# A change to a kernel

A Trainium2 kernel in raw Bass. Each change is traced through the code before it is run; then its result is given, and at the end why.

## The inputs

From the reference program:

~~~python
kernel_name = 'mk_lm_tower_d2_tok_ids512_r4_344c06'
~~~

The reference program's inputs, by name, type and shape:

~~~text
x: int32 [32, 256]
L0_tok_emb_table: float32 [8001, 128]
L0_tok_pos_emb: float32 [1024, 128]
L0_tok_conv_w: float32 [4, 128, 1, 7]
L0_tok_conv_b: float32 [4, 128]
L0_tok_ln_g: float32 [4, 128]
L0_tok_ln_b: float32 [4, 128]
L0_tok_w1: float32 [4, 128, 256]
L0_tok_b1: float32 [4, 256]
L0_tok_grn_w: float32 [4, 256]
L0_tok_grn_b: float32 [4, 256]
L0_tok_w2: float32 [4, 256, 128]
L0_tok_b2: float32 [4, 128]
L0_attn_ln_w: float32 [128]
L0_attn_ln_b: float32 [128]
L0_attn_W_in: float32 [128, 128]
L0_attn_conv_w: float32 [64, 64, 5]
L0_attn_conv_b: float32 [64]
L0_attn_nu_log: float32 [64]
L0_attn_theta_log: float32 [64]
L0_attn_gamma_log: float32 [64]
L0_attn_B_re: float32 [64, 64]
L0_attn_B_im: float32 [64, 64]
L0_attn_C_re: float32 [64, 64]
L0_attn_C_im: float32 [64, 64]
L0_attn_W_out: float32 [128, 64]
L0_attn_b_out: float32 [128]
L0_ffn_gate_w: float32 [128, 16]
L0_ffn_w1: float32 [16, 128, 512]
L0_ffn_b1: float32 [16, 512]
L0_ffn_w2: float32 [16, 512, 128]
L0_ffn_b2: float32 [16, 128]
L0_ffn_sw1: float32 [128, 512]
L0_ffn_sb1: float32 [512]
L0_ffn_sw2: float32 [512, 128]
L0_ffn_sb2: float32 [128]
L1_attn_w_qkv: float32 [128, 384]
L1_attn_b_qkv: float32 [384]
L1_attn_w_dconv: float32 [8, 1, 9, 1]
L1_attn_w_proj: float32 [128, 128]
L1_attn_b_proj: float32 [128]
L1_ffn_Wr: float32 [128, 8]
L1_ffn_br: float32 [8]
L1_ffn_W1: float32 [8, 128, 512]
L1_ffn_b1: float32 [8, 512]
L1_ffn_W2: float32 [8, 512, 128]
L1_ffn_b2: float32 [8, 128]
~~~

## The kernel

This version passes the check below. Parts that the changes do not touch are left out, as marked.

~~~python
from contextlib import ExitStack
import concourse.bass as bass
from concourse import mybir
F32 = mybir.dt.float32
BF16 = mybir.dt.bfloat16
I32 = mybir.dt.int32
ALU = mybir.AluOpType
ACT = mybir.ActivationFunctionType
AX = mybir.AxisListType.X
P = 128
C = 128
T = 8192
SEQ = 256
UNIT = 1024
NU = T // UNIT
UB = UNIT // SEQ
UT = UNIT // P
NT = T // P
L = 4
KC = 7
VOCAB_ROWS = 8001
class Stage:
    def __init__(self, nc, tag):
        self.nc, self.tag, self.ctx, self.sems = nc, tag, ExitStack(), []
    def __enter__(self):
        self.ctx.__enter__()
        return self
    def __exit__(self, *a):
        self.ctx.__exit__(*a)
        if self.sems and a[0] is None:
            self.nc.clear_and_free_semaphores(self.sems)
            self.nc.all_engine_barrier()
    def sb(self, name, shape, dt=F32):
        return self.ctx.enter_context(self.nc.sbuf_tensor(f"{self.tag}_{name}", shape, dt))
    def pb(self, name, shape, dt=F32):
        return self.ctx.enter_context(self.nc.psum_tensor(f"{self.tag}_{name}", shape, dt))
    def sem(self, name):
        self.sems.append(self.nc.alloc_semaphore(f"{self.tag}_{name}"))
        return self.sems[-1]
    def sem2(self, name):
        return [self.sem(f"{name}{u}") for u in range(2)]
    def block(self):
        return self.ctx.enter_context(self.nc.Block())
def bc(ap, at, n):
    pat = [list(x) for x in ap.ap]
    pat.insert(at, [0, n])
    return bass.AP(tensor=ap.tensor, offset=ap.offset, ap=pat)
def wait_alone(eng, sem, value, tick):
    eng.wait_ge(sem, value)
    eng.sem_inc(tick, 1)
# ... lines 51 to 55 left out
        def _(pool):
            pool.memset(k["ident"][:, :], 0.0)
            pool.memset(k["mean"][:, :], 1.0 / C)
            pool.memset(k["ones"][:, :], 1.0)
            pool.memset(k["nhalf"][:, :], -0.5)
            pool.memset(k["half"][:, :], 0.5)
            pool.memset(k["half_mean"][:, :], 0.5 / C)
            pool.drain()
            pool.affine_select(out=k["ident"][:, :], in_=k["ident"][:, :], compare_op=ALU.not_equal, fill=1.0,
                               base=0, pattern=[[-1, P]], channel_multiplier=1)
            pool.drain()
            pool.tensor_tensor(k["cent"][:, :], k["ident"][:, :], k["mean"][:, :], ALU.subtract)
def token_embedding(nc, k, x, emb, pos, hT):
    with Stage(nc, "emb") as s:
# ... lines 70 to 84 left out
        def _(sp):
            sp.dma_start(ids[:, :], x.rearrange("a (b p) -> (a b) p", p=P)).then_inc(s_in, 16)
            sp.dma_start(posr[:, :, :], pos[0:SEQ, :].rearrange("(a p) c -> p a c", p=P)).then_inc(s_in, 16)
        @block.vector
        def _(dve):
# ... lines 90 to 95 left out
            with dve.Fori(0, NU // 2) as j:
                for u in range(2):
                    dve.wait_ge(s_ps[u], j + 1)
                    dst = hT[:, bass.ds(j * 2 * UNIT + u * UNIT, UNIT)].rearrange("p (b t) -> p b t", t=SEQ)
                    dve.tensor_tensor(dst, ps[:, u, :].rearrange("p (b t) -> p b t", t=SEQ),
                                      bc(posT[:, :], 1, UB), ALU.add).then_inc(s_hT[u], 1)
        @block.gpsimd
        def _(pool):
            pool.wait_ge(s_idx, 1)
            with pool.Fori(0, NU // 2) as j:
                for u in range(2):
                    pool.wait_ge(s_free[u], j + 1)
                    pool.tensor_copy(idc[:, u, :], idx[:, bass.ds(j * 2 * UT + u * UT, UT)])
                    pool.drain()
                    for t in range(UT):
                        pool.indirect_dma_start(rows[:, u, t, :], None, emb,
                                                bass.IndirectOffsetOnAxis(ap=idc[:, u, t:t + 1], axis=0))\
                            .then_inc(s_rows[u], 16)
# ... lines 114 to 130 left out
def block_weights(nc, k, w, d):
    with Stage(nc, "bwt") as s:
# ... lines 133 to 143 left out
        NIN = 10
        @block.sync
        def _(sp):
# ... lines 147 to 157 left out
            ):
                sp.dma_start(dst, src, allow_slow_non_contiguous=True).then_inc(s_in, 16)
        @block.vector
        def _(dve):
            dve.wait_ge(s_in, 16 * NIN)
            dve.memset(w["cw"][:, L, :], 0.0)
            dve.memset(w["cb"][:, L:L + 1], 0.0)
            dve.tensor_tensor(w1g[:, :, :], w1r[:, :, :], bc(lg[:, :], 2, 2 * C), ALU.mult).then_inc(s_g, 1)
            dve.wait_ge(s_mm, 1)
            dve.tensor_copy(w["w1"][:, :, :], ps_w[:, :, :])
            dve.tensor_tensor(w["b1"][:, :, :], b1[:, :, :],
                              ps_b[:, 0:2 * L].rearrange("p (l h) -> p l h", h=2), ALU.add)
            dve.tensor_tensor(w["b2"][:, :], b2[:, :], ps_b[:, 2 * L:3 * L], ALU.add)
        @block.tensor
        def _(pe):
            pe.wait_ge(s_in, 16 * NIN)
            pe.wait_ge(s_g, 1)
            for l in range(L):
                pe.matmul(ps_w[:, l, :], k["cent"][:, :], w1g[:, l, :], start=True, stop=True)
                for h in range(2):
                    pe.matmul(ps_b[:, 2 * l + h:2 * l + h + 1], w1r[:, l, h * C:(h + 1) * C], lb[:, l:l + 1],
                              start=True, stop=True)
                for h in range(2):
                    last = pe.matmul(ps_b[:, 2 * L + l:2 * L + l + 1], w["w2"][:, l, h, :], gb[:, l, h:h + 1],
                                     start=(h == 0), stop=(h == 1))
            last.then_inc(s_mm, 1)
def convnext_blocks(nc, k, w, hT, table, ybuf2):
    NALL = L * NU
    LAG = 3
    NP = NU // 2
    with Stage(nc, "cnx") as s:
        y = s.sb("y", [P, 2, UNIT])
        ysq = s.sb("ysq", [P, 2, UNIT])
        yn = s.sb("yn", [P, 2, UNIT])
        gl = s.sb("gl", [P, 2, 2, UNIT])
        junk = s.sb("junk", [P, 2, UB, SEQ], BF16)
        w1c = s.sb("w1c", [P, 2 * C])
        w2s = s.sb("w2s", [P, 2, 2, UB, C])
        out = s.sb("out", [P, 2, UNIT])
        st = s.sb("st", [P, 2, 2 * UT])
        rs = s.sb("rs", [P, 2, UT])
        ss = s.sb("ss", [P, 2, 2, UB])
        g = s.sb("g", [P, 2, 2, UB])
        gm = s.sb("gm", [P, 2, UB])
        gs = s.sb("gs", [P, 2, 2, UB])
        ps_wide = s.pb("pswide", [P, UNIT])
        ps_inv = s.pb("psinv", [P, UNIT])
        ps_out = s.pb("psout", [P, UNIT])
        ps_st = s.pb("psst", [P, 512])
        ps_gm = s.pb("psgm", [P, 512])
        S = {n: s.sem(n) for n in ("mid", "conv", "sq", "stat", "stc", "rs", "inv", "norm", "w1", "gelu", "ss", "g",
                                   "gm", "sc", "w2s", "w2", "out", "wl")}
        s_tick = s.sem("tick")
        CE = CAP1 // P
        empty = s.sb("empty", [P, CE, ROW1])
        num = s.sb("num", [P, CE], I32)
        s_empty, s_fill = s.sem("empty"), s.sem("fill")
        block = s.block()
        mid = KC // 2
        def seqs(ap):
            return ap.rearrange("p (b t) -> p b t", t=SEQ)
        class Item:
            def __init__(self, j, u, lag):
                self.v = (u - lag) & 1
                q = j + (u - lag) // 2
                self.n = q * 2 + self.v
                self.there = not isinstance(j, int) or 0 <= self.n < NALL
                if self.there:
                    self.l = q // NP
                    self.col = (q & (NP - 1)) * (2 * UNIT) + self.v * UNIT
            def unit(self):
                return hT[:, self.col:self.col + UNIT] if isinstance(self.col, int) else hT[:, bass.ds(self.col, UNIT)]
        def one(ap, i):
            return ap[:, i:i + 1] if isinstance(i, int) else ap[:, bass.ds(i, 1)]
        def steps(eng, step):
            fill = (LAG + 1) // 2
            for j in range(fill):
                step(j, 0)
                step(j, 1)
            with eng.Fori(fill, NALL // 2) as j:
                step(j, 0)
                step(j, 1)
            for n in range(NALL, NALL + LAG):
                step(n // 2, n % 2)
        @block.sync
        def _(sp):
            sp.wait_ge(s_empty, 1)
            for e in range(E1):
                sp.dma_start(table[e * CAP1:(e + 1) * CAP1, :].rearrange("(t p) c -> p t c", p=P), empty[:, :, :])\
                    .then_inc(s_fill, 16)
            sp.dma_start(ybuf2[T:T + CAP1, :].rearrange("(t p) c -> p t c", p=P), empty[:, :, 0:C]).then_inc(s_fill, 16)
            sp.wait_ge(s_fill, 16 * (E1 + 1))
        @block.vector
        def _(dve):
            def taps(i, some):
                src, dst = seqs(i.unit()), seqs(y[:, i.v, :])
                for t in some:
                    o = t - mid
                    a, b = max(0, -o), SEQ - max(0, o)
                    last = dve.scalar_tensor_tensor(dst[:, :, a:b], src[:, :, a + o:b + o],
                                                    w["cw"][:, i.l, t:t + 1], dst[:, :, a:b], ALU.mult, ALU.add)
                    if t < KC - 1:
                        dve.drain()
                return last
            def step(j, u):
                this, norm, last = Item(j, u, 0), Item(j, u, 1), Item(j, u, 3)
                if last.there:
                    v = last.v
                    dve.wait_ge(S["gm"], last.n + 1)
                    dve.tensor_scalar(gm[:, v, :], ps_gm[:, v * UB:(v + 1) * UB], 1e-6, None, ALU.add)
                    dve.drain()
                    dve.reciprocal(gm[:, v, :], gm[:, v, :])
                    dve.drain()
                    dve.tensor_tensor(gs[:, v, :, :], g[:, v, :, :], bc(gm[:, v, :], 1, 2), ALU.mult)
                    dve.drain()
                    for h in range(2):
                        scaled = dve.tensor_scalar(gs[:, v, h, :], gs[:, v, h, :], w["gw"][:, last.l, h:h + 1], 1.0,
                                                   ALU.mult, ALU.add)
                    scaled.then_inc(S["sc"], 1)
                if this.there:
                    dve.wait_ge(S["mid"], this.n + 1)
                    taps(this, [t for t in range(KC) if t != mid]).then_inc(S["conv"], 1)
                if norm.there:
                    dve.wait_ge(S["inv"], norm.n + 1)
                    dve.tensor_tensor(yn[:, norm.v, :], y[:, norm.v, :], ps_inv[:, :], ALU.mult)\
                        .then_inc(S["norm"], 1)
            steps(dve, step)
        @block.scalar
        def _(act):
            def middle(i):
                act.activation(y[:, i.v, :], i.unit(), ACT.Identity, bias=one(w["cb"], i.l),
                               scale=w["cw"][:, i.l, mid:mid + 1]).then_inc(S["mid"], 1)
            def squares(i, h):
                for b in range(UB):
                    last = act.activation(junk[:, h, b, :], gl[:, i.v, h, b * SEQ:(b + 1) * SEQ], ACT.Square,
                                          accum_out=ss[:, i.v, h, b:b + 1])
                return last
            middle(Item(0, 0, 0))
            def step(j, u):
                this, after, wide, small = Item(j, u, 0), Item(j, u, -1), Item(j, u, 1), Item(j, u, 2)
                if this.there:
                    act.wait_ge(S["conv"], this.n + 1)
                    act.activation(ysq[:, this.v, :], y[:, this.v, :], ACT.Square).then_inc(S["sq"], 1)
                if after.there:
                    if wide.there:
                        wait_alone(act, S["norm"], wide.n + 1, s_tick)
                    middle(after)
                if wide.there:
                    wait_alone(act, S["w1"], wide.n * 2 + 1, s_tick)
                    act.activation(gl[:, wide.v, 0, :], ps_wide[:, :], ACT.Gelu, bias=w["b1"][:, wide.l, 0:1])\
                        .then_inc(S["gelu"], 1)
                if this.there:
                    act.wait_ge(S["stat"], this.n + 1)
                    act.activation(st[:, this.v, :], ps_st[:, this.v * 2 * UT:(this.v + 1) * 2 * UT], ACT.Copy)\
                        .then_inc(S["stc"], 1)
                if wide.there:
                    act.drain()
                    squares(wide, 0)
                    wait_alone(act, S["w1"], wide.n * 2 + 2, s_tick)
                    act.activation(gl[:, wide.v, 1, :], ps_wide[:, :], ACT.Gelu, bias=w["b1"][:, wide.l, 1:2])\
                        .then_inc(S["gelu"], 1)
                    act.drain()
                    squares(wide, 1).then_inc(S["ss"], 1)
                if small.there:
                    wait_alone(act, S["w2"], small.n + 1, s_tick)
                    act.activation(out[:, small.v, :], ps_out[:, :], ACT.Identity, bias=one(w["b2"], small.l))\
                        .then_inc(S["out"], 1)
            steps(act, step)
        @block.gpsimd
        def _(pool):
            pool.memset(empty[:, :, :], 0.0)
            pool.iota(num[:, :], pattern=[[P, CE]], base=T, channel_multiplier=1)
            pool.drain()
            pool.tensor_copy(empty[:, :, C], num[:, :]).then_inc(s_empty, 1)
            def step(j, u):
                i = Item(j, u, 2)
                if i.there:
                    wait_alone(pool, S["sc"], i.n + 1, s_tick)
                    for h in range(2):
                        last = pool.tensor_tensor(w2s[:, i.v, h, :, :], bc(w["w2"][:, i.l, h, :], 1, UB),
                                                  bc(gs[:, i.v, h, :], 2, C), ALU.mult)
                    last.then_inc(S["w2s"], 1)
                i = Item(j, u, 0)
                if i.there:
                    pool.wait_ge(S["stc"], i.n + 1)
                    pool.tensor_tensor(rs[:, i.v, :], st[:, i.v, 0:UT], st[:, i.v, 0:UT], ALU.mult)
                    pool.drain()
                    pool.tensor_tensor(rs[:, i.v, :], st[:, i.v, UT:2 * UT], rs[:, i.v, :], ALU.subtract)
                    pool.drain()
                    pool.tensor_scalar(rs[:, i.v, :], rs[:, i.v, :], 0.0, 1e-6, ALU.max, ALU.add)
                    pool.drain()
                    pool.tensor_tensor(rs[:, i.v, :], rs[:, i.v, :], k["nhalf"][:, 0:UT], ALU.pow)\
                        .then_inc(S["rs"], 1)
                    if u == 0:
                        if not isinstance(j, int) or j > 0:
                            wait_alone(pool, S["w1"], i.n * 2, s_tick)
                        pool.tensor_copy(w1c[:, :], w["w1"][:, i.l, :]).then_inc(S["wl"], 1)
                i = Item(j, u, 1)
                if i.there:
                    pool.wait_ge(S["ss"], i.n + 1)
                    pool.tensor_tensor(g[:, i.v, :, :], ss[:, i.v, :, :],
                                       k["half"][:, 0:2 * UB].rearrange("p (a b) -> p a b", a=2), ALU.pow)\
                        .then_inc(S["g"], 1)
                i = Item(j, u, 2)
                if i.there:
                    wait_alone(pool, S["out"], i.n + 1, s_tick)
                    pool.tensor_tensor(i.unit(), i.unit(), out[:, i.v, :], ALU.add)
            steps(pool, step)
        @block.tensor
        def _(pe):
            def widen(i, h):
                for c in range(2):
                    last = pe.matmul(ps_wide[:, c * 512:(c + 1) * 512], w1c[:, h * C:(h + 1) * C],
                                     yn[:, i.v, c * 512:(c + 1) * 512], start=True, stop=True)
                last.then_inc(S["w1"], 1)
            def narrow(i):
                for b in range(UB):
                    for h in range(2):
                        last = pe.matmul(ps_out[:, b * SEQ:(b + 1) * SEQ], w2s[:, i.v, h, b, :],
                                         gl[:, i.v, h, b * SEQ:(b + 1) * SEQ], start=(h == 0), stop=(h == 1))
                last.then_inc(S["w2"], 1)
            def means(i, q, src):
                for t in range(UT):
                    o = i.v * 2 * UT + q * UT + t
                    last = pe.matmul(ps_st[:, o:o + 1], src[:, i.v, t * P:(t + 1) * P], k["mean"][:, 0:1],
                                     start=True, stop=True)
                return last
            def step(j, u):
                this, wide, small = Item(j, u, 0), Item(j, u, 1), Item(j, u, 2)
                if this.there:
                    pe.wait_ge(S["conv"], this.n + 1)
                    means(this, 0, y)
                if small.there:
                    pe.wait_ge(S["g"], small.n + 1)
                    for h in range(2):
                        last = pe.matmul(ps_gm[:, small.v * UB:(small.v + 1) * UB], k["half_mean"][:, :],
                                         g[:, small.v, h, :], start=(h == 0), stop=(h == 1))
                    last.then_inc(S["gm"], 1)
                if wide.there:
                    if u == 1:
                        pe.wait_ge(S["wl"], j + 1)
                    pe.wait_ge(S["norm"], wide.n + 1)
                    if small.there:
                        pe.wait_ge(S["gelu"], wide.n * 2)
                    widen(wide, 0)
                if this.there:
                    pe.wait_ge(S["sq"], this.n + 1)
                    means(this, 1, ysq).then_inc(S["stat"], 1)
                if wide.there:
                    pe.wait_ge(S["gelu"], wide.n * 2 + 1)
                    widen(wide, 1)
                if small.there:
                    pe.wait_ge(S["w2s"], small.n + 1)
                    if Item(j, u, 3).there:
                        pe.wait_ge(S["out"], small.n)
                    narrow(small)
                if this.there:
                    pe.wait_ge(S["rs"], this.n + 1)
                    for t in range(UT):
                        last = pe.matmul(ps_inv[:, t * P:(t + 1) * P], bc(rs[:, this.v, t:t + 1], 1, P)[:, :, 0],
                                         k["ident"][:, :], start=True, stop=True)
                    last.then_inc(S["inv"], 1)
            steps(pe, step)
S_ = 64
KA = 5
E0 = 16
ROW = C + E0
TWO_PI_HI, TWO_PI_LO = 6.28125, 0.0019353071795864769
PI = 3.14159265358979
ROUND = 12582912.0
def lru_weights(nc, k, w, d):
    with Stage(nc, "lwt") as s:
        wi = s.sb("wi", [P, C])
        wit = s.sb("wit", [P, C])
        lnw = s.sb("lnw", [P, 2])
        cw = s.sb("cw", [S_, S_, KA])
        cwt = s.sb("cwt", [S_, KA + 1, S_])
        cb = s.sb("cb", [S_, 1])
# ... lines 436 to 453 left out
        NIN = 21
        @block.sync
        def _(sp):
# ... lines 457 to 468 left out
            ):
                sp.dma_start(dst, src, allow_slow_non_contiguous=True).then_inc(s_in, 16)
        @block.scalar
        def _(act):
            act.wait_ge(s_in, 16 * NIN)
            act.activation(ex[:, :], par[:, :], ACT.Exp).then_inc(s_ex, 1)
            act.drain()
            act.activation(lm[:, :], ex[:, 0:1], ACT.Exp, scale=-1.0).then_inc(s_lm, 1)
            act.wait_ge(s_q, 1)
            act.activation(tr[:, :], ang[:, :], ACT.Sin).then_inc(s_sin, 1)
        @block.vector
        def _(dve):
# ... lines 481 to 494 left out
            for part in (TWO_PI_HI, TWO_PI_LO):
                dve.scalar_tensor_tensor(ang[:, :], q[:, :], -part, ang[:, :], ALU.mult, ALU.add)
                dve.drain()
            dve.tensor_scalar(ang[:, :], ang[:, :], PI, -PI, ALU.min, ALU.max).then_inc(s_q, 1)
            dve.wait_ge(s_lm, 1)
            dve.memset(w["decay"][:, :], 1.0)
# ... lines 501 to 561 left out
def lru_block(nc, k, w, hT, x2T, lg, xrows, ybuf):
    NP = NU // 2
    W = SEQ + 4
    with Stage(nc, "lru") as s:
        hx = s.sb("hx", [P, 2, UNIT])
        hsq = s.sb("hsq", [P, 2, UNIT])
        st = s.sb("st", [P, 2, 2 * UT])
# ... lines 569 to 589 left out
        S = {n: s.sem2(n) for n in names}
        s_pad, s_tick = s.sem("pad"), s.sem("tick")
# ... lines 592 to 594 left out
        def bank(u, n, rows=slice(0, P)):
            return ps[rows, u, n:n + 2, :].rearrange("p a b -> p (a b)")
        @block.sync
        def _(sp):
            with sp.Fori(0, NP) as j:
                for u in range(2):
                    rows = lambda t: t[bass.ds(j * 2 * UNIT + u * UNIT, UNIT), :].rearrange("(t p) c -> p t c", p=P)
                    sp.wait_ge(S["h1"][u], j + 1)
                    sp.dma_start(rows(ybuf), htk[:, u, :, :]).then_inc(S["sy"][u], 16)
                    sp.wait_ge(S["x2"][u], j + 1)
                    sp.dma_start(rows(xrows[:, 0:C]), x2[:, u, :].rearrange("p (t c) -> p t c", c=C))\
                        .then_inc(S["sx"][u], 16)
            for u in range(2):
                sp.wait_ge(S["sy"][u], 16 * NP)
                sp.wait_ge(S["sx"][u], 16 * NP)
        @block.scalar
        def _(act):
            with act.Fori(0, NP) as j:
                for u in range(2):
                    wait_alone(act, S["y"][u], j, s_tick)
                    act.activation(hx[:, u, :], hT[:, bass.ds(j * 2 * UNIT + u * UNIT, UNIT)], ACT.Copy)\
                        .then_inc(S["hx"][u], 1)
                    act.drain()
                    act.activation(hsq[:, u, :], hx[:, u, :], ACT.Square).then_inc(S["sq"][u], 1)
                for u in range(2):
                    act.wait_ge(S["T1"][u], j + 1)
                    act.wait_ge(S["sy"][u], j * 16)
                    act.activation(st[:, u, :], ps[:, u, 2, 0:2 * UT], ACT.Copy).then_inc(S["st"][u], 1)
                    act.activation(flat(htk[:, u, :, :]), bank(u, 0), ACT.Copy).then_inc(S["htk"][u], 1)
                for u in range(2):
                    act.wait_ge(S["Tz"][u], j + 1)
                    act.activation(zT[:, u, :], bank(u, 0), ACT.Copy).then_inc(S["zT"][u], 1)
                for u in range(2):
                    act.wait_ge(S["win"][u], j + 1)
# ... lines 629 to 636 left out
                for u in range(2):
                    act.wait_ge(S["T2"][u], j + 1)
                    act.activation(x2c[:, u, :], bank(u, 2), ACT.Copy).then_inc(S["x2c"][u], 1)
                    act.activation(x2T[:, bass.ds(j * 2 * UNIT + u * UNIT, UNIT)], bank(u, 2), ACT.Copy)\
                        .then_inc(S["x2T"][u], 1)
        @block.gpsimd
        def _(pool):
# ... lines 644 to 648 left out
            with pool.Fori(0, NP) as j:
                for u in range(2):
                    mean, sq = st[:, u, 0:UT], st[:, u, UT:2 * UT]
                    pool.wait_ge(S["st"][u], j + 1)
                    pool.tensor_tensor(va[:, u, :], mean, mean, ALU.mult)
                    pool.drain()
# ... lines 655 to 669 left out
                    pool.drain()
                    pool.tensor_tensor(rz[:, u, :], rz[:, u, :], r1[:, u, :], ALU.mult).then_inc(S["rs"][u], 1)
                for u in range(2):
                    pool.wait_ge(S["x1"][u], j + 1)
# ... lines 674 to 682 left out
                for u in range(2):
                    wait_alone(pool, S["bn"][u], j + 1, s_tick)
                    pool.tensor_scalar(rb[:, u, :], ba[:, u, :, 1], 1e-5, None, ALU.add)
                    pool.drain()
                    pool.tensor_tensor(rb[:, u, :], rb[:, u, :], nh, ALU.pow).then_inc(S["rb"][u], 1)
        @block.vector
        def _(dve):
            with dve.Fori(0, NP) as j:
                for u in range(2):
                    dve.wait_ge(S["rs"][u], j + 1)
                    dve.wait_ge(S["htk"][u], j + 1)
                    for t in range(UT):
# ... lines 695 to 701 left out
                for u in range(2):
# ... lines 703 to 708 left out
                    dve.scalar_tensor_tensor(seqs(tb[S_:P, u, :]), seqs(bank(u, 0, slice(0, S_))), w["bsw"][S_:P, 0:1],
                                             bc(w["sinr"][S_:P, :], 1, UB), ALU.add, ALU.mult).then_inc(S["t"][u], 1)
                for u in range(2):
                    dve.wait_ge(S["u"][u], j + 1)
# ... lines 713 to 745 left out
        def _(pe):
# ... lines 747 to 749 left out
            with pe.Fori(0, NP) as j:
                for u in range(2):
                    pe.wait_ge(S["sq"][u], j + 1)
                    pe.wait_ge(S["x2T"][u], j)
                    pe.wait_ge(S["lgc"][u], j)
# ... lines 755 to 810 left out
H = 512
HT = H // P
CH = 512
CT = CH // P
SEG = P // E0
ST = NT // SEG
def softmax_experts(nc, k, lg, pT, xrows):
    with Stage(nc, "smx") as s:
# ... lines 819 to 824 left out
        def _(dve):
            dve.tensor_reduce(mx[:, :], lg[:, :, :], AX, ALU.max)
            dve.drain()
            dve.tensor_tensor(lg[:, :, :], lg[:, :, :], bc(mx[:, :], 2, E0), ALU.subtract).then_inc(s_sub, 1)
            dve.wait_ge(s_exp, 1)
            dve.tensor_reduce(mx[:, :], lg[:, :, :], AX, ALU.add)
# ... lines 831 to 839 left out
        def _(act):
            act.wait_ge(s_sub, 1)
            act.activation(lg[:, :, :], lg[:, :, :], ACT.Exp).then_inc(s_exp, 1)
        @block.tensor
        def _(pe):
            pe.wait_ge(s_pc, 1)
            for t in range(ST):
                last = pe.transpose(ps[:, t // 4, (t % 4) * P:(t % 4 + 1) * P],
                                    pr[:, t, :, :].rearrange("p s e -> p (s e)"), k["ident"][:, :])
            last.then_inc(s_t, 1)
        @block.sync
        def _(sp):
            sp.wait_ge(s_pr, 1)
            sp.dma_start(xrows[:, C:ROW].rearrange("(t p) e -> p t e", p=P), lg[:, :, :],
                         allow_slow_non_contiguous=True).then_inc(s_x, 16)
            sp.wait_ge(s_x, 16)
def select_and_shared(nc, k, d, x2T, pT, idx, shared):
    with Stage(nc, "sel") as s:
        w1 = s.sb("w1", [P, H])
# ... lines 859 to 891 left out
        psc = s.pb("psc", [P, 512])
        s_in, s_set, s_tick = s.sem("in"), s.sem("set"), s.sem("tick")
# ... lines 894 to 902 left out
        NCH = T // CH
        @block.sync
        def _(sp):
            for dst, src in ((w1[:, :], d["sw1"]), (w2[:, :, :], d["sw2"].rearrange("(k p) c -> p k c", p=P)),
                             (b1[:, :], d["sb1"].rearrange("(k p) -> p k", p=P)), (b2[:, :], bc(d["sb2"], 0, P))):
                sp.dma_start(dst, src, allow_slow_non_contiguous=True).then_inc(s_in, 16)
        @block.gpsimd
        def _(pool):
# ... lines 911 to 934 left out
        def _(act):
            act.wait_ge(s_in, 64)
            with act.Fori(0, NCH // 2) as j:
                for u in range(2):
                    for m in range(HT):
                        act.wait_ge(s_hid[m], 2 * j + u + 1)
                        act.activation(hs[:, u, m, :], psh[:, m, :], ACT.Gelu_apprx_tanh, bias=b1[:, m:m + 1])\
                            .then_inc(s_gel[m], 1)
# ... lines 943 to 1021 left out
        def _(pe):
            pe.wait_ge(s_in, 64)
            pe.wait_ge(s_set, 1)
            with pe.Fori(0, NCH // 2) as j:
                def count(n):
                    pe.wait_ge(s_cnt, n + 1)
                    pe.matmul(psc[:, 0:1], same[:, :], cnt[:, 0:1], start=True, stop=True).then_inc(s_sum, 1)
                for u in range(2):
                    for m in range(HT):
# ... lines 1031 to 1045 left out
            pe.matmul(psc[:, 1:2], same[:, :], cnt[:, 0:1], start=True, stop=True)
            pe.matmul(psc[:, 2:3], lower[:, :], cnt[:, 1:2], start=True, stop=True).then_inc(s_tot, 1)
            pe.wait_ge(s_cs, 1)
            pe.matmul(psc[:, 3:4], lower[:, :], rk[:, T // SEG - 1:T // SEG], start=True, stop=True).then_inc(s_off, 1)
            pe.wait_ge(s_v, 1)
            for t in range(ST):
# ... lines 1052 to 1069 left out
def experts_choice(nc, k, d, idx, xrows, ybuf):
    with Stage(nc, "moe") as s:
        w1 = s.sb("w1", [P, 2, H])
# ... lines 1073 to 1083 left out
        S = {n: s.sem2(n) for n in ("w", "x", "T", "xT", "out", "y", "add", "free")}
        s_hid = [s.sem(f"hid{n}") for n in range(HT)]
        s_gel = [s.sem(f"gel{n}") for n in range(HT)]
        s_tick = s.sem("tick")
        block = s.block()
        NE2 = E0 // 2
        NW = 4
        @block.sync
        def _(sp):
            def load(e, u):
                for dst, src in (
                    (w1[:, u, :], d["w1"][e, :, :].rearrange("a c h -> (a c) h")),
                    (w2[:, u, :, :], d["w2"][e, :, :].rearrange("a (k p) c -> p (a k) c", p=P)),
                    (b1[:, u, :], d["b1"][e, :].rearrange("a (k p) -> p (a k)", p=P)),
                    (b2[:, u, :], bc(d["b2"][e, :], 0, P).rearrange("q a c -> q (a c)")),
                ):
                    sp.dma_start(dst, src, allow_slow_non_contiguous=True).then_inc(S["w"][u], 16)
            for u in range(2):
                load(slice(u, u + 1), u)
# ... lines 1103 to 1107 left out
        def _(pool):
            def gather(u):
                pool.drain()
                for t in range(CT):
                    pool.indirect_dma_start(xg[:, u, t, :], None, xrows,
                                            bass.IndirectOffsetOnAxis(ap=idc[:, u, t:t + 1], axis=0))\
                        .then_inc(S["x"][u], 16)
            def scatter(u):
                for t in range(CT):
                    pool.indirect_dma_start(ybuf, bass.IndirectOffsetOnAxis(ap=idc[:, u, t:t + 1], axis=0),
                                            yo[:, u, t, :], None, compute_op=ALU.add).then_inc(S["add"][u], 16)
# ... lines 1119 to 1121 left out
            with pool.Fori(0, NE2 - 1) as j:
                for u in range(2):
                    pool.wait_ge(S["y"][u], j + 1)
                    wait_alone(pool, S["add"][1 - u], (j + u) * 16 * CT, s_tick)
                    scatter(u)
                    wait_alone(pool, S["add"][u], (j + 1) * 16 * CT, s_tick)
                    pool.tensor_copy(idc[:, u, :], idx[:, bass.ds(2 * j + 2 + u, 1), :].rearrange("p a g -> p (a g)"))
                    gather(u)
# ... lines 1130 to 1135 left out
        def _(act):
            with act.Fori(0, NE2) as j:
                for u in range(2):
                    act.wait_ge(S["w"][u], (j + 1) * 16 * NW)
                    for m in range(HT):
                        act.wait_ge(s_hid[m], 2 * j + u + 1)
                        act.activation(hs[:, u, m, :], psh[:, m, :], ACT.Gelu_apprx_tanh, bias=b1[:, u, m:m + 1])\
                            .then_inc(s_gel[m], 1)
# ... lines 1144 to 1183 left out
NH, HD = 8, C // 8
KD = 9
# ... lines 1186 to 1188 left out
DUMP = E1 * CAP1
def attention_block(nc, k, d, shared, ybuf, x4, lg, ybuf2):
    NP = NU // 2
    W = SEQ + KD - 1
    with Stage(nc, "att") as s:
# ... lines 1194 to 1206 left out
        sq = s.sb("sq", [P, 2, UT, 2 * C])
# ... lines 1208 to 1223 left out
        S = {n: s.sem2(n) for n in names}
        s_in, s_set, s_tick, s_mask = s.sem("in"), s.sem("set"), s.sem("tick"), s.sem("mask")
# ... lines 1226 to 1228 left out
        bank = lambda u, n, m=2: ps[:, u, n:n + m, :].rearrange("p a b -> p (a b)")
        NIN = 9
        @block.sync
        def _(sp):
# ... lines 1233 to 1238 left out
            ):
                sp.dma_start(dst, src, allow_slow_non_contiguous=True).then_inc(s_in, 16)
            with sp.Fori(0, NP) as j:
                for u in range(2):
# ... lines 1243 to 1253 left out
        def _(act):
            act.wait_ge(s_in, 16 * (NIN - 1))
            with act.Fori(0, NP) as j:
                for u in range(2):
                    act.wait_ge(S["Tx"][u], j + 1)
                    act.activation(xT[:, u, :], bank(u, 0), ACT.Copy).then_inc(S["xT"][u], 1)
                for u in range(2):
                    act.wait_ge(S["qk"][u], j + 1)
                    act.activation(sq[:, u, :, :], qk[:, u, :, :], ACT.Square).then_inc(S["sq"][u], 1)
                for u in range(2):
                    act.wait_ge(S["vT"][u], j + 1)
# ... lines 1265 to 1268 left out
                for u in range(2):
                    act.wait_ge(S["Tq"][u], j + 1)
                    act.activation(qT[:, u, :], bank(u, 0), ACT.Copy).then_inc(S["qT"][u], 1)
                act.drain()
                for u in range(2):
                    act.wait_ge(S["o2"][u], j + 1)
                    act.activation(sq[:, u, :, 0:C], on[:, u, :, :], ACT.Square).then_inc(S["osq"][u], 1)
                for u in range(2):
                    act.wait_ge(S["T4"][u], j + 1)
                    act.activation(x4T[:, u, :], bank(u, 2), ACT.Copy).then_inc(S["x4T"][u], 1)
                act.drain()
        @block.gpsimd
        def _(pool):
# ... lines 1282 to 1290 left out
            pool.wait_ge(s_in, 16 * (NIN - 1))
            def rsqrt(dst, src, eps):
                if eps:
                    pool.tensor_scalar(dst, src, eps, None, ALU.add)
                    pool.drain()
                    src = dst
                return src
            nh = k["nhalf"]
            with pool.Fori(0, NP) as j:
                for u in range(2):
                    wait_alone(pool, S["ld"][u], (j + 1) * 16, s_tick)
                    pool.tensor_tensor(ht[:, u, :, :], ht[:, u, :, :],
                                       shared[:, bass.ds(j * 2 * UT + u * UT, UT), :], ALU.add).then_inc(S["h3"][u], 1)
                for u in range(2):
                    wait_alone(pool, S["bn"][u], j + 1, s_tick)
                    rsqrt(rb[:, u, :], ba[:, u, :, 1], 1e-5)
                    pool.tensor_tensor(rb[:, u, :], rb[:, u, :], nh[:, 0:UT], ALU.pow).then_inc(S["rb"][u], 1)
# ... lines 1308 to 1321 left out
                for u in range(2):
                    wait_alone(pool, S["bn2"][u], j + 1, s_tick)
                    rsqrt(rb[:, u, :], ba[:, u, :, 1], 1e-5)
                    pool.tensor_tensor(rb[:, u, :], rb[:, u, :], nh[:, 0:UT], ALU.pow).then_inc(S["rb2"][u], 1)
                for u in range(2):
                    wait_alone(pool, S["x4"][u], j + 1, s_tick)
                    pool.tensor_copy(x4[:, bass.ds(j * 2 * UT + u * UT, UT), 0:C], xa[:, u, :, :])\
                        .then_inc(S["x4c"][u], 1)
        @block.vector
        def _(dve):
            def norm_stats(u, done):
                for t in range(UT):
                    dve.bn_stats(bs[:, u, t, :], ht[:, u, t, :])
                dve.drain()
                for t in range(UT):
                    last = dve.bn_aggr(ba[:, u, t, :], bs[:, u, t, :])
                last.then_inc(done, 1)
            def normalize(u, done):
                for t in range(UT):
                    last = dve.tensor_scalar(xa[:, u, t, :], ht[:, u, t, :], ba[:, u, t, 0:1], rb[:, u, t:t + 1],
                                             ALU.subtract, ALU.mult)
                last.then_inc(done, 1)
# ... lines 1344 to 1346 left out
            with dve.Fori(0, NP) as j:
# ... lines 1348 to 1358 left out
                for u in range(2):
                    dve.wait_ge(S["V"][u], j + 1)
                    dve.tensor_tensor(v[:, u, :, :], bank(u, 0).rearrange("p (t n) -> p t n", n=C),
                                      bc(bq[:, 2 * C:3 * C], 1, UT), ALU.add).then_inc(S["v"][u], 1)
                    dve.wait_ge(S["sq"][u], j + 1)
                    dve.tensor_reduce(rr[:, u, :, :].rearrange("p t h -> p (t h)"), heads(sq[:, u, :, :]), AX,
                                      ALU.add).then_inc(S["ssq"][u], 1)
# ... lines 1366 to 1369 left out
                for u in range(2):
                    dve.wait_ge(S["at"][u], j + 1)
                    dve.tensor_tensor(am[:, u, :, :], bank(u, 2, 1).rearrange("p (b n) -> p b n", n=P),
                                      bc(mask[:, :], 1, UB), ALU.mult).then_inc(S["am"][u], 1)
                for u in range(2):
                    dve.wait_ge(S["vp"][u], j + 1)
# ... lines 1376 to 1419 left out
        def _(pe):
            pe.wait_ge(s_in, 16 * (NIN - 1))
            tile = lambda u, n, t: ps[:, u, n + t // 4, (t % 4) * P:(t % 4 + 1) * P]
            cols = lambda ap, t: ap[:, t * P:(t + 1) * P]
            def transposes(u, n, src, done):
                for t in range(UT):
                    last = pe.transpose(tile(u, n, t), src(t), k["ident"][:, :])
                last.then_inc(done, 1)
# ... lines 1428 to 1481 left out
def route(nc, k, x4, lg, table):
    with Stage(nc, "rte") as s:
        A = lambda n, dt=F32: s.sb(n, [P, NT, E1], dt)
        pr, one1, one2, tmp = A("pr"), A("one1"), A("one2"), A("tmp")
        both, run, reset = (s.sb(n, [P, E1, NT]) for n in ("both", "run", "reset"))
# ... lines 1487 to 1497 left out
        before = s.sb("before", [P, P])
# ... lines 1499 to 1502 left out
        s_row, s_put, s_tick = s.sem2("row"), s.sem2("put"), s.sem("tick")
# ... lines 1504 to 1506 left out
        def _(pool):
# ... lines 1508 to 1520 left out
            with pool.Fori(0, NU // 2) as j:
                for u in range(2):
                    wait_alone(pool, s_put[u], j * 16 * 2 * UT, s_tick)
                    pool.tensor_copy(at[:, u, :, :], sloti[:, :, bass.ds(j * 2 * UT + u * UT, UT)])
                    wait_alone(pool, s_row[u], j + 1, s_tick)
                    pool.drain()
                    for t in range(UT):
# ... lines 1528 to 1534 left out
        def _(act):
            act.wait_ge(s_sub, 1)
            act.activation(pr[:, :, :], pr[:, :, :], ACT.Exp).then_inc(s_exp, 1)
        @block.vector
        def _(dve):
            dve.wait_ge(s_set, 1)
            dve.tensor_reduce(f[:, :], lg[:, :, :], AX, ALU.max)
            dve.drain()
            dve.tensor_tensor(pr[:, :, :], lg[:, :, :], bc(f[:, :], 2, E1), ALU.subtract).then_inc(s_sub, 1)
            dve.wait_ge(s_exp, 1)
            dve.tensor_reduce(f[:, :], pr[:, :, :], AX, ALU.add)
# ... lines 1546 to 1620 left out
        def _(pe):
            pe.wait_ge(s_set, 1)
            pe.wait_ge(s_run, 1)
            pe.matmul(ps[:, :], before[:, :], both[:, :, :].rearrange("p e t -> p (e t)"), start=True, stop=False)
            pe.matmul(ps[:, :], k["ones"][:, :], run[:, :, :].rearrange("p e t -> p (e t)"), start=False,
                      stop=True).then_inc(s_pos, 1)
def top2_experts(nc, k, d, table, ybuf2, out):
    NC1 = CAP1 // CH
    with Stage(nc, "mo2") as s:
        w1 = s.sb("w1", [P, 2, H])
# ... lines 1631 to 1641 left out
        S = {n: s.sem2(n) for n in ("w", "x", "T", "xT", "out", "y", "add", "wfree")}
        s_hid = [s.sem(f"hid{n}") for n in range(HT)]
        s_gel = [s.sem(f"gel{n}") for n in range(HT)]
        s_tick, s_o = s.sem("tick"), s.sem("o")
        block = s.block()
        NE2 = E1 // 2
        NW = 4
        BODY = 2 * NC1
        HALF = BODY // 2
        @block.sync
        def _(sp):
            def load(e, u):
                for dst, src in (
                    (w1[:, u, :], d["W1"][e, :, :].rearrange("a c h -> (a c) h")),
                    (w2[:, u, :, :], d["W2"][e, :, :].rearrange("a (k p) c -> p (a k) c", p=P)),
                    (b1[:, u, :], d["b1"][e, :].rearrange("a (k p) -> p (a k)", p=P)),
                    (b2[:, u, :], bc(d["b2"][e, :], 0, P).rearrange("q a c -> q (a c)")),
                ):
                    sp.dma_start(dst, src, allow_slow_non_contiguous=True).then_inc(S["w"][u], 16)
# ... lines 1661 to 1674 left out
        def _(pool):
            with pool.Fori(0, NE2) as j:
                for i in range(BODY):
                    u = i % 2
                    wait_alone(pool, S["y"][u], j * HALF + i // 2 + 1, s_tick)
                    if i % NC1 == 0:
                        for q in range(2):
                            wait_alone(pool, S["add"][q], (j * HALF + (i + 1 - q) // 2) * 16 * CT, s_tick)
                    for t in range(CT):
                        pool.indirect_dma_start(ybuf2, bass.IndirectOffsetOnAxis(ap=idc[:, u, t:t + 1], axis=0),
                                                yo[:, u, t, :], None, compute_op=ALU.add).then_inc(S["add"][u], 16)
        @block.scalar
        def _(act):
            with act.Fori(0, NE2) as j:
                for i in range(BODY):
                    u, e = i % 2, i // NC1
                    if i % NC1 == 0:
                        act.wait_ge(S["w"][e], (j + 1) * 16 * NW)
                    for m in range(HT):
                        act.wait_ge(s_hid[m], j * BODY + i + 1)
                        act.activation(hs[:, u, m, :], psh[:, m, :], ACT.Gelu, bias=b1[:, e, m:m + 1])\
                            .then_inc(s_gel[m], 1)
# ... lines 1697 to 1699 left out
                def evac(i):
                    u = i % 2
                    dve.wait_ge(S["T"][u], j * HALF + i // 2 + 1)
                    dve.tensor_copy(xT[:, u, :], psx[:, u, :]).then_inc(S["xT"][u], 1)
# ... lines 1704 to 1726 left out
                def gathered(i):
                    u = i % 2
                    pe.wait_ge(S["x"][u], (j * HALF + i // 2 + 1) * 16)
                    for t in range(CT):
                        last = pe.transpose(psx[:, u, t * P:(t + 1) * P], xg[:, u, t, 0:C], k["ident"][:, :])
                    last.then_inc(S["T"][u], 1)
                def up(i):
                    u, e = i % 2, i // NC1
                    if i % NC1 == 0:
                        pe.wait_ge(S["w"][e], (j + 1) * 16 * NW)
                    pe.wait_ge(S["xT"][u], j * HALF + i // 2 + 1)
                    for m in range(HT):
                        pe.wait_ge(s_gel[m], j * BODY + i)
                        pe.matmul(psh[:, m, :], w1[:, e, m * P:(m + 1) * P], xT[:, u, :], start=True,
                                  stop=True).then_inc(s_hid[m], 1)
                def down(i):
                    u, e = i % 2, i // NC1
                    pe.wait_ge(S["y"][u], j * HALF + i // 2)
                    for m in range(HT):
                        pe.wait_ge(s_gel[m], j * BODY + i + 1)
                    for t in range(CT):
                        for m in range(HT):
                            last = pe.matmul(pso[:, u, t * P:(t + 1) * P], hs[:, u, m, t * P:(t + 1) * P],
                                             w2[:, e, m, :], start=(m == 0), stop=(m == HT - 1))
                    last.then_inc(S["out"][u], 1)
# ... lines 1752 to 1755 left out
def tower(nc, d, out):
    xrows = nc.dram_tensor("xrows", [T, ROW], F32, kind="Internal").ap()
    ybuf = nc.dram_tensor("ybuf", [T, C], F32, kind="Internal").ap()
    ybuf2 = nc.dram_tensor("ybuf2", [T + CAP1, C], F32, kind="Internal").ap()
    table = nc.dram_tensor("table", [DUMP + 2 * T, ROW1], F32, kind="Internal").ap()
# ... lines 1761 to 1768 left out
            w = {"w1": st.sb("w1", [P, L, 2 * C]), "w2": st.sb("w2", [P, L, 2, C]), "cw": st.sb("cw", [P, L + 1, KC]),
                 "cb": st.sb("cb", [P, L + 1]), "gw": st.sb("gw", [P, L, 2]), "b1": st.sb("b1", [P, L, 2]),
                 "b2": st.sb("b2", [P, L])}
# ... lines 1772 to 1797 left out
_INS = ["x"] + ["L0_tok_" + n for n in ("emb_table", "pos_emb", "conv_w", "conv_b", "ln_g", "ln_b", "w1", "b1", "grn_w", "grn_b",
# ... lines 1799 to 1804 left out
def kernel(**inputs):
# ... lines 1806 to 1811 left out
    for name in _INS:
        a = _np.ascontiguousarray(inputs[name])
        arrays[f"{name}_dram"] = a
        d[name] = nc.dram_tensor(f"{name}_dram", a.shape, _mybir.dt.from_np(a.dtype), kind="ExternalInput").ap()
    out = nc.dram_tensor("out_dram", (32, SEQ, C), _mybir.dt.from_np(_np.dtype("float32")), kind="ExternalOutput").ap()
# ... lines 1817 to 1820 left out
~~~

## The check

Each version is built for the chip and then run in the instruction-level simulator with its race detector on. The run must end, and the outputs must be finite and agree with the reference within bounds. A version can fail by a data race, a semaphore race, a deadlock, NaN or inf, wrong values, a read of memory that it has not written, or a refusal by the build. The simulator fills memory that was never written with NaN and refuses most reads of bytes that still belong to an earlier tile. The race detector takes semaphore waits and drains, with what follows from them, as order. Queue order serves between TensorE's matmuls and transposes, except in the row-tile case below; on another engine it does not order a compute instruction's write after an earlier compute instruction's read, whatever the distance. It also counts as data races, when nothing orders them, two engines on one PSUM bank and 32-partition quadrant, reads included; two matmuls from different row tiles of one tiling mode into one bank and quadrant; and two Pool instructions in which different Q7 cores both read or both write the same 16 partitions, the cores being counted from each operand's start partition. A wait on an engine's compute instruction covers its earlier compute instructions. Most reads of SBUF or PSUM bytes last written under another tensor's name are refused, padding included.

## Change 1, to the kernel above

~~~diff
--- before.py
+++ after.py
@@ -194,7 +194,7 @@
         w1c = s.sb("w1c", [P, 2 * C])
         w2s = s.sb("w2s", [P, 2, 2, UB, C])
         out = s.sb("out", [P, 2, UNIT])
-        st = s.sb("st", [P, 2, 2 * UT])
+        st = s.sb("st", [P, 2, UT])
         rs = s.sb("rs", [P, 2, UT])
         ss = s.sb("ss", [P, 2, 2, UB])
         g = s.sb("g", [P, 2, 2, UB])
@@ -203,9 +203,9 @@
         ps_wide = s.pb("pswide", [P, UNIT])
         ps_inv = s.pb("psinv", [P, UNIT])
         ps_out = s.pb("psout", [P, UNIT])
-        ps_st = s.pb("psst", [P, 512])
-        ps_gm = s.pb("psgm", [P, 512])
-        S = {n: s.sem(n) for n in ("mid", "conv", "sq", "stat", "stc", "rs", "inv", "norm", "w1", "gelu", "ss", "g",
+        ps_c = s.pb("psc", [P, UNIT])
+        ps_gm = ps_c[:, 512:512 + UB]
+        S = {n: s.sem(n) for n in ("mid", "conv", "cent", "sq", "stat", "stc", "rs", "inv", "norm", "w1", "gelu", "ss", "g",
                                    "gm", "sc", "w2s", "w2", "out", "wl")}
         s_tick = s.sem("tick")
         CE = CAP1 // P
@@ -264,7 +264,7 @@
                 if last.there:
                     v = last.v
                     dve.wait_ge(S["gm"], last.n + 1)
-                    dve.tensor_scalar(gm[:, v, :], ps_gm[:, v * UB:(v + 1) * UB], 1e-6, None, ALU.add)
+                    dve.tensor_scalar(gm[:, v, :], ps_gm, 1e-6, None, ALU.add)
                     dve.drain()
                     dve.reciprocal(gm[:, v, :], gm[:, v, :])
                     dve.drain()
@@ -295,20 +295,20 @@
             middle(Item(0, 0, 0))
             def step(j, u):
                 this, after, wide, small = Item(j, u, 0), Item(j, u, -1), Item(j, u, 1), Item(j, u, 2)
-                if this.there:
-                    act.wait_ge(S["conv"], this.n + 1)
-                    act.activation(ysq[:, this.v, :], y[:, this.v, :], ACT.Square).then_inc(S["sq"], 1)
                 if after.there:
                     if wide.there:
                         wait_alone(act, S["norm"], wide.n + 1, s_tick)
                     middle(after)
+                if this.there:
+                    act.wait_ge(S["cent"], this.n + 1)
+                    act.activation(ysq[:, this.v, :], ps_c[:, :], ACT.Square).then_inc(S["sq"], 1)
                 if wide.there:
                     wait_alone(act, S["w1"], wide.n * 2 + 1, s_tick)
                     act.activation(gl[:, wide.v, 0, :], ps_wide[:, :], ACT.Gelu, bias=w["b1"][:, wide.l, 0:1])\
                         .then_inc(S["gelu"], 1)
                 if this.there:
                     act.wait_ge(S["stat"], this.n + 1)
-                    act.activation(st[:, this.v, :], ps_st[:, this.v * 2 * UT:(this.v + 1) * 2 * UT], ACT.Copy)\
+                    act.activation(st[:, this.v, :], ps_c[:, 0:UT], ACT.Copy)\
                         .then_inc(S["stc"], 1)
                 if wide.there:
                     act.drain()
@@ -340,11 +340,7 @@
                 i = Item(j, u, 0)
                 if i.there:
                     pool.wait_ge(S["stc"], i.n + 1)
-                    pool.tensor_tensor(rs[:, i.v, :], st[:, i.v, 0:UT], st[:, i.v, 0:UT], ALU.mult)
-                    pool.drain()
-                    pool.tensor_tensor(rs[:, i.v, :], st[:, i.v, UT:2 * UT], rs[:, i.v, :], ALU.subtract)
-                    pool.drain()
-                    pool.tensor_scalar(rs[:, i.v, :], rs[:, i.v, :], 0.0, 1e-6, ALU.max, ALU.add)
+                    pool.tensor_scalar(rs[:, i.v, :], st[:, i.v, :], 1e-6, None, ALU.add)
                     pool.drain()
                     pool.tensor_tensor(rs[:, i.v, :], rs[:, i.v, :], k["nhalf"][:, 0:UT], ALU.pow)\
                         .then_inc(S["rs"], 1)
@@ -376,23 +372,14 @@
                         last = pe.matmul(ps_out[:, b * SEQ:(b + 1) * SEQ], w2s[:, i.v, h, b, :],
                                          gl[:, i.v, h, b * SEQ:(b + 1) * SEQ], start=(h == 0), stop=(h == 1))
                 last.then_inc(S["w2"], 1)
-            def means(i, q, src):
-                for t in range(UT):
-                    o = i.v * 2 * UT + q * UT + t
-                    last = pe.matmul(ps_st[:, o:o + 1], src[:, i.v, t * P:(t + 1) * P], k["mean"][:, 0:1],
-                                     start=True, stop=True)
-                return last
             def step(j, u):
                 this, wide, small = Item(j, u, 0), Item(j, u, 1), Item(j, u, 2)
                 if this.there:
                     pe.wait_ge(S["conv"], this.n + 1)
-                    means(this, 0, y)
-                if small.there:
-                    pe.wait_ge(S["g"], small.n + 1)
-                    for h in range(2):
-                        last = pe.matmul(ps_gm[:, small.v * UB:(small.v + 1) * UB], k["half_mean"][:, :],
-                                         g[:, small.v, h, :], start=(h == 0), stop=(h == 1))
-                    last.then_inc(S["gm"], 1)
+                    for c in range(2):
+                        last = pe.matmul(ps_c[:, c * 512:(c + 1) * 512], k["cent"][:, :],
+                                         y[:, this.v, c * 512:(c + 1) * 512], start=True, stop=True)
+                    last.then_inc(S["cent"], 1)
                 if wide.there:
                     if u == 1:
                         pe.wait_ge(S["wl"], j + 1)
@@ -402,7 +389,10 @@
                     widen(wide, 0)
                 if this.there:
                     pe.wait_ge(S["sq"], this.n + 1)
-                    means(this, 1, ysq).then_inc(S["stat"], 1)
+                    for t in range(UT):
+                        last = pe.matmul(ps_c[:, t:t + 1], ysq[:, this.v, t * P:(t + 1) * P], k["mean"][:, 0:1],
+                                         start=True, stop=True)
+                    last.then_inc(S["stat"], 1)
                 if wide.there:
                     pe.wait_ge(S["gelu"], wide.n * 2 + 1)
                     widen(wide, 1)
@@ -417,6 +407,11 @@
                         last = pe.matmul(ps_inv[:, t * P:(t + 1) * P], bc(rs[:, this.v, t:t + 1], 1, P)[:, :, 0],
                                          k["ident"][:, :], start=True, stop=True)
                     last.then_inc(S["inv"], 1)
+                if wide.there:
+                    pe.wait_ge(S["g"], wide.n + 1)
+                    for h in range(2):
+                        last = pe.matmul(ps_gm, k["half_mean"][:, :], g[:, wide.v, h, :], start=(h == 0), stop=(h == 1))
+                    last.then_inc(S["gm"], 1)
             steps(pe, step)
 S_ = 64
 KA = 5
~~~

### Trace

1. Hunks in order.
 - `st` shrinks to `[P, 2, UT]` (SBUF).
 - PSUM: `ps_st` and `ps_gm` (one bank each) are replaced by `ps_c` `[P, UNIT]`, 1024 fp32, two banks. `ps_gm = ps_c[:, 512:512 + UB]` is four columns at the start of its second bank, with no slot per parity. Semaphore `cent` is new.
 - Vector: the `tensor_scalar` into `gm` reads `ps_gm` whole.
 - Scalar: `middle(after)` moves ahead of the square. The square waits for `cent` and reads `ps_c[:, :]`. The `st` copy reads `ps_c[:, 0:UT]`.
 - Pool: mean², subtract and max go; one add of 1e-6 stays ahead of `pow`.
 - PE: `means` goes. Two matmuls with `k["cent"]` fill `ps_c` and increment `cent`. The `gm` matmul leaves the middle of the step (item small) for its end (item wide). The variance matmuls write `ps_c[:, t:t + 1]`.

2. PSUM space. Before: 2+2+2+1+1 = 8 banks. After: `ps_wide`, `ps_inv`, `ps_out` and `ps_c`, 4 × 2 = 8 banks. The Trainium skill gives 8 banks per partition, so it fits. Each matmul writes at most 512 columns inside one bank.

3. Arithmetic. `k["cent"]` is `ident` minus `mean`, symmetric, so the product is y minus its channel mean. The mean of its square is the variance, and `rs` = (var + 1e-6)^-0.5. `yn` still multiplies uncentred `y`, while `w["w1"]` was centred through `k["cent"]` in `block_weights`. The formula holds.

4. Numbering. For step s = 2j+u, `Item(j, u, lag).n` is s − lag: with j=1, u=1, lag 3, q = 1 + (−2)//2 = 0 and v = 0, so n = 0. Engine steps run s = 0..34; NALL = 4·8 = 32.

5. Bank 0 of `ps_c`, one item n. PE `cent(n)` writes; ACT waits for `cent` n+1, squares, increments `sq`; PE waits for `sq` n+1, then writes eight variance columns; ACT waits for `stat`, copies `st`, increments `stc`; Pool waits for `stc`, makes `rs`; PE waits for `rs` n+1. Can `cent(n+1)` overtake the `st` read? PE passed `pe.wait_ge(S["rs"], this.n + 1)` first, which follows that read. Bank 0 is ordered.

6. Buffers whose waits moved.
 - `ysq` slot reuse: ACT passed `stat` of item n−2 before squaring item n.
 - `st` slot reuse: ACT's wait on `norm` of n−1 follows `inv`, then `rs`, of n−1, which lies after Pool's reads for n−2.
 - `y` slot rewritten by `middle(n+1)`: the last readers of item n−1 are PE's `cent(n−1)`, ahead of `inv` of n−1, and the vector `yn` product, covered by the `norm` wait. At s=0 there is no wide item and slot 1 is fresh.
 - `g` slot reuse: Pool step s waited for `sc` of item s−2 before writing `g` of item s−1, so the readers of item s−3 are done.

7. Does the new order stall? PE step s ends with `pe.wait_ge(S["g"], wide.n + 1)`. Pool writes that `g` in step s after `ss` of item s−1, which ACT makes after PE's `widen(wide, 1)`, earlier in the same PE step. Pool step s first waits for `sc` of s−2, from vector step s+1, which needs `gm` of s−2, made at the end of PE step s−1, plus vector step s complete (`inv` of s−1, also PE step s−1). Within PE step s, ACT's `cent(s)` wait needs only `conv(s)`. No cycle. At s=32 the wide item 31 still gets its `gm`; vector step 34 reads it.

8. Bank 1. Is the `gm` value read before the next `cent` matmul covers it? The writer for item m is `pe.matmul(ps_gm, ...)` at the end of PE step m+1. The reader is `dve.tensor_scalar(gm[:, v, :], ps_gm, 1e-6, None, ALU.add)` with `last` = `Item(j, u, 3)`, so it runs in vector step m+3. Between these lies PE step m+2, which opens with the matmuls into `ps_c[:, c * 512:(c + 1) * 512]`; c=1 covers columns 512..1023, including 512..515.

9. First trip, m = 0. PE step 1 (j=0, u=1) ends with `gm` → 1. PE step 2 waits for `conv` ≥ 3 and writes `cent(2)`. Vector step 2 does `taps(2)`, raising `conv` to 3; next waits for `inv` ≥ 2 (given before `gm(0)` in PE step 1) and writes `yn`. Only in vector step 3 (j=1, u=1) come the wait for `gm` ≥ 1 and the read of `ps_gm`. Thus PE's permission, `conv` = 3, precedes the read in vector program order.

10. Could another wait place the read ahead of `cent(2)`? PE waits by then: `rs` ≥ 2 and `g` ≥ 1 in step 1, `conv` ≥ 3 in step 2. Pool step 1 has no item s−2 = −1, so it waits for no `sc`. In a middle trip s, Pool waits for `sc` of s−2, but that comes back to PE through `w2s` and `rs` after `cent(s)` is issued; it protects the next `gm` write, not the earlier overwrite. Nor does the vector queue wait for `cent`. The read and PE's write of the same columns are unordered.

11. Middle trip, m = 10. `gm(10)` ends PE step 11; `cent(12)` opens PE step 12 after `conv` ≥ 13; vector reads in step 13. Same picture. ACT's square of item 12 reads all of `ps_c` after `cent` 13, so ACT and the vector engine can also be in bank 1 together with no wait between. The Trainium skill's PSUM page says different engines on one bank and quadrant collide, reads included. Last trip: PE step 33 has no `this`, so `gm(31)`, made at the end of PE step 32, survives; items 0..29 do not.

12. Values. If `cent(m+2)` lands first, the vector engine takes four columns of centred y as the GRN mean. That would be finite but wrong, a consequence of the same missing order.

13. Other accesses. `gm` written in bank 1 against ACT's square: PE passed `sq` in the same step. `gm` written against the earlier `ps_gm` read: PE's `rs` wait follows Pool's `sc` wait. The `start=True` of `gm` falls after the closed `cent` group. Operands are legal: one PSUM input on the vector instruction, and Pool touches only SBUF. Parts of `constants`, `block_weights` and `tower` are left out; nothing here rests on them.

14. Weighing. Building and progress show no fault. The fault lies in `ps_gm` sharing the bank that `cent` rewrites one PE step before the vector read, with only `conv` of the earlier vector step as a gate. It recurs from item 0 and does not depend on timing for the race detector; wrong values come second. The forecast is a data race on `ps_c` bank 1, between the PE `cent` matmul and the vector read of `ps_gm` (or the ACT square beside it).

Verdict before the run: it fails with a data race (chance of passing: 3 in 100).

### Result

The version failed with a data race.

~~~text
PsumBankConflict: PSUM bank conflict (core 0): DVE READ(cnx_psc) and the earlier PE WRITE(cnx_psc) both use PSUM bank 7, partitions 0-31, and nothing orders them: the earlier instruction is PE instruction #131 and engine DVE is only synchronized with PE instructions through #129.
Prior Instruction I-1127 :  PE Matmult out=[dt.float32@cnx_psc_set+512:[[1024, 128], [1, 512]]] in=[dt.float32@cnx_y_set+512:[[2048, 128], [1, 512]], dt.float32@top_cent_set:[[128, 128], [1, 128]]] start_tensor_calc=True stop_tensor_calc=True tile_size=(128, 128) tile_position=(0, 0)  update:S[cnx_cent]++1
Current Instruction I-413 : DVE TensorScalarPtr wait:S[cnx_gm]>=1 out=[dt.float32@cnx_gm_set:[[8, 128], [1, 4]]] in=[dt.float32@cnx_psc_set+512:[[1024, 128], [1, 4]], 0.000001] op0=AluOpType.add reverse0=False op1=AluOpType.bypass reverse1=False apply_transpose=False is_tensor_scalar_addr=False is_scalar_tensor_tensor=False is_tensor_tensor_scan=False negate_second_output=False 
~~~

## Trying a fix

Step 9 found it: PE #131, output `cnx_psc_set+512` with `cnx_cent`++1, is the c=1 matmul of item 2; the vector read with `cnx_gm`>=1 is item 0's and knows PE only through #129. That read has to precede item 2's `conv` increment, hence lag 2.

~~~diff
--- before.py
+++ after.py
@@ -261,5 +261,5 @@
                 return last
             def step(j, u):
-                this, norm, last = Item(j, u, 0), Item(j, u, 1), Item(j, u, 3)
+                this, norm, last = Item(j, u, 0), Item(j, u, 1), Item(j, u, 2)
                 if last.there:
                     v = last.v
~~~

Vector step s now reads `gm` of s-2 before raising `conv` of s, which PE awaits before `cent` of s. The new risk is a cycle, but that `gm` ends PE step s-1 and needs only vector steps through s-1. In step 32, without `conv`, `w2s` of item 30 orders its read before the `gm` of 31. Slots of `g` and `gs` stay guarded through `sc` and `gm`. A pass is likely; a later hidden race is the remaining doubt. Chance of passing: 90 in 100.

The patched version passed the check.

The run confirms that the one-line patch passes the check; it was not run on a chip. It cures the fault, since the vector read of `ps_gm` now precedes the `conv` increment that admits the next `cent` matmuls. It gives up an overlap: the taps of step s now wait for `gm` of item s-2, the end of PE step s-1, where they waited for item s-3. The change stays whole.

## Why change 1 failed

The deciding rule is the Trainium skill's, on its PSUM page: different engines on one bank and quadrant at once collide, reads included. In the original kernel `ps_gm` had a bank of its own, `psgm`, written only by the `gm` matmuls. The vector read ran one step behind its matmul, and the next `gm` matmul waits for a `g` that follows that read through `sc`. A chip could raise that error, or read centred `y` as the GRN mean where `cent` lands first (not run).

The trace in hindsight. The forecast was right, and steps 8 to 10 decided it. Recounted: 35 steps, 32 items, 8 banks, items 0 to 29 overwritten. Step 11's second overlap, the scalar square of `ps_c` against the vector read, is closed in the patched version too: the square waits for `cent`, which waits for the `conv` raised after the read. The result does not show the wrong values of step 12 (not run). Nothing decisive rested on left-out lines.

To carry over. When a small PSUM result is moved into a bank that another matmul refills each step, find the step in which the result is read, and check that some wait holds the next refill until after that read. Check too that every other engine's access to that bank and quadrant is ordered against the read.
